# Pre-norm cross-attention followed by a capacity-limited top-two expert feed-forward layer

A Trainium2 kernel in raw Bass, and a series of changes to it. Each change is traced through the code, then its result is given.

`timeline` builds one list of (stage, index) entries for 16 batches of 8 head pairs, and the engines take their stages from it in list order. Weights and activations are split into a float32r head and a remainder: for most of them the activation engine writes the head and raises a `_hi` semaphore, then the vector engine writes the remainder and raises a `_lo` semaphore. The tensor engine waits on the `_lo` counts and multiplies into PSUM, where `bank` rotates banks 5 to 7 and waits for the semaphore of the stage that last used the bank. Raw weight pieces are staged in memory that later holds `v`, `prob` and `probt`, so writers of those buffers wait for a `split_lo` count. After attention, tokens are scattered by expert into a table, and a second phase reads them back expert by expert, runs the feed-forward products and adds the weighted rows to the output.

## The inputs

The reference program's inputs, by name, type and shape:

~~~text
x: float32 [16, 256, 256]
ctx_768: float32 [16, 256, 192]
L0_xattn_w_q: float32 [256, 1024]
L0_xattn_w_k: float32 [192, 1024]
L0_xattn_w_v: float32 [192, 1024]
L0_xattn_w_o: float32 [1024, 256]
L0_xattn_b_o: float32 [256]
L0_ffn_router_w: float32 [256, 8]
L0_ffn_router_b: float32 [8]
L0_ffn_w1: float32 [8, 256, 1024]
L0_ffn_b1: float32 [8, 1024]
L0_ffn_w2: float32 [8, 1024, 256]
L0_ffn_b2: float32 [8, 256]
~~~

## The kernel

This version passes the check below. Parts that the changes do not touch are left out, as marked.

~~~python
from contextlib import ExitStack
import concourse.bass as bass
from concourse import mybir
F32 = mybir.dt.float32
F32R = mybir.dt.float32r
BF16 = mybir.dt.bfloat16
I32 = mybir.dt.int32
ALU = mybir.AluOpType
ACT = mybir.ActivationFunctionType
AX = mybir.AxisListType
P = 128
B, S, D = 16, 256, 256
CD = 192
HD = 64
INNER = 1024
PAIRS = INNER // P
ST = S // P
DC = D // P
NE, HID = 8, 1024
HC = HID // P
N = B * S
CAP = -(-N * 5 // (NE * 4))
ET = CAP // P
EPS = 1e-5
SCALE = HD ** -0.5
BIG = 65536.0
ID, GATE = D, D + 1
ROW = D + 1 + NE
HALF = CAP // 2
STEPS = B * PAIRS
TURNS = -(-ET // 2)
TURN_AFTER = (3, 5, 7)
WSPLITS = 4
SPLITS = [(0, 0), (1, 0), (2, 0), (0, 1), (1, 1), (2, 1), (3, 0), (3, 1)]
assert len(TURN_AFTER) == TURNS and WSPLITS <= ET
assert CAP == ET * P and CAP % 2 == 0 and HALF <= 512
def timeline():
    out = [("ln1_stats", 0), ("ctx", 0), ("split", 0), ("ln1", 0), ("split", 1), ("xt", 0), ("q", 0), ("k", 0),
           ("split", 2), ("split", 3)]
    for i in range(STEPS + PAIRS):
        b, c = divmod(i, PAIRS)
        item = i // 2 + 1
        if i < STEPS:
            out += [("scores", i)]
        if 1 <= i <= STEPS:
            out += [("norm0", i - 1), ("norm1", i - 1)]
        if item < STEPS // 2:
            out += [("k" if i % 2 == 0 else "q", item)]
        if i < STEPS:
            out += [("exp1", i)]
        if 2 <= i < STEPS + 2:
            out += [("pv", i - 2)]
        if b == 0:
            out += {0: [("v", 0), ("v", 1), ("ln1_stats", 1), ("ctx", 1), ("split", 4)],
                    1: [("split", 5), ("split", 6), ("split", 7), ("ln1", 1)],
                    2: [("v", 2), ("xt", 1)],
                    3: [("v", 3)]}.get(c, [])
        if b + 1 < B:
            v_at = (1, 2, 5, 7) if b else (3, 4, 5, 7)
            if c == 0 and b:
                out += [("xt", b + 1)]
            if c in v_at:
                out += [("v", 4 * (b + 1) + v_at.index(c))]
        if 0 <= b - 1 < B - 1:
            out += {3: [("o", ST * (b - 1))], 4: [("o", ST * (b - 1) + 1), ("ln2_stats", b - 1)],
                    5: [("ln2", b - 1)], 6: [("x2t", b - 1)], 7: [("logits", b - 1)]}.get(c, [])
        if 0 <= b - 2 < B - 1:
            out += {0: [("gate", b - 2)], 1: [("rank", b - 2)], 2: [("pos", b - 2), ("slot", b - 2)],
                    3: [("pick", b - 2)]}.get(c, [])
        if b + 2 < B:
            out += {5: [("ln1_stats", b + 2)], 6: [("ln1", b + 2), ("ctx", b + 2)]}.get(c, [])
        if 1 <= i <= STEPS:
            out += [("turn", i - 1)]
    out += [("o", ST * B - 2), ("o", ST * B - 1)]
    out += [(stage, B - 1) for stage in ("ln2_stats", "ln2", "x2t", "logits", "gate", "rank", "pos", "slot", "pick")]
    return out
TIMELINE = timeline()
WORK_BANKS = 3
WORKS = [(s, n) for s, n in TIMELINE if s in ("xt", "q", "k", "v", "o", "x2t", "logits", "pos")]
WORK_READ = {"xt": "xt_lo", "q": "q_lo", "k": "k_lo", "v": "v_sb", "o": "x2", "x2t": "x2t_sb",
             "logits": "biased", "pos": "slots"}
def w_piece(w, cut):
    n = w.shape[1] // (WSPLITS // 2)
    return w[:, cut * n:(cut + 1) * n, :]
def build(nc, x, ctxt, wq, wk, wv, wo, bo, rw, rb, w1, b1, w2, b2, out_rows):
    es = ExitStack()
    with es:
        sems = {}
        def sem(name):
            if name not in sems:
                sems[name] = es.enter_context(nc.semaphore("s_" + name))
            return sems[name]
        def sb(stack, name, shape, dt=F32):
            return stack.enter_context(nc.sbuf_tensor(name, [P, *shape], dt))
        psum = es.enter_context(nc.psum_tensor("psum", [P, 8, 512], F32))
        table = nc.dram_tensor("slot_table", [NE * CAP, ROW], F32, kind="Internal").ap()
        ident = sb(es, "ident", [P])
        b1t = sb(es, "b1t", [NE, HC])
        first = ExitStack()
        wqh, wql = (sb(first, n, [DC, INNER], F32R) for n in ("wqh", "wql"))
# ... lines 101 to 162 left out
        rows = sb(late, "rows", [2, ET, ROW])
        rowi = sb(late, "rowi", [2, ET], I32)
        y = sb(late, "y", [2, ET, D])
        b2_all = sb(late, "b2_all", [NE, D])
        flat = lambda t: t.rearrange("p a b s -> p (a b s)")
        raw = [v[:, 0, 0, :], v[:, 0, 1, :], flat(prob[:, 1, :, :, :]), flat(probt[:, 0, :, :, :]),
               v[:, 1, 0, :], v[:, 1, 1, :], flat(prob[:, 2, :, :, :]), flat(probt[:, 1, :, :, :])]
        def pieces(at):
            which, half = SPLITS[at]
            if which == 3:
                part = slice(half * PAIRS // 2, (half + 1) * PAIRS // 2)
                return raw[at].rearrange("p (k n) -> p k n", k=PAIRS // 2), woh[:, part, :], wol[:, part, :]
            cols = slice(half * 512, (half + 1) * 512)
            return (raw[at].rearrange("p (k n) -> p k n", k=2), (wqh, wkh, wvh)[which][:, :, cols],
                    (wql, wkl, wvl)[which][:, :, cols])
        block = es.enter_context(nc.Block())
        def all_stored(eng):
            eng.wait_ge(sem("spare_clear"), 16)
            for r in range(2):
                eng.wait_ge(sem(f"x2_out{r}"), 16 * B // 2)
        ring3 = lambda n: n % 3
        @block.sync
        def _(sp):
            def load_x(b):
                if b >= 3:
                    sp.wait_ge(sem("x2"), ST * (b - 2))
                sp.dma_start(xin[:, ring3(b), :, :], x[b].rearrange("(t p) d -> p t d", p=P))\
                  .then_inc(sem(f"x_in{ring3(b)}"), 16)
            def load_ctx(b):
                if b >= 2:
                    sp.wait_ge(sem("ctx"), b - 1)
                cols = slice(b * S, (b + 1) * S)
                sp.dma_start(c0[:, b % 2, :], ctxt[0:P, cols]).then_inc(sem(f"ctx_in{b % 2}"), 16)
                for h in range(2):
                    sp.dma_start(c1[h * HD:(h + 1) * HD, b % 2, :], ctxt[P:CD, cols])\
                      .then_inc(sem(f"ctx_in{b % 2}"), 16)
            def load_piece(at):
                which, half = SPLITS[at]
                w, cols = (wq, wk, wv, wo)[which], slice(half * 512, (half + 1) * 512)
                dst = pieces(at)[0]
                if which == 0:
                    sp.dma_start(dst, w[:, cols].rearrange("(k p) n -> p k n", p=P)).then_inc(sem(f"w_in{at}"), 16)
                elif which == 3:
                    sp.dma_start(dst, w[cols, :].rearrange("(k p) n -> p k n", p=P)).then_inc(sem(f"w_in{at}"), 16)
                else:
                    sp.dma_start(dst[:, 0, :], w[0:P, cols]).then_inc(sem(f"w_in{at}"), 16)
                    for h in range(2):
                        sp.dma_start(dst[h * HD:(h + 1) * HD, 1, :], w[P:CD, cols]).then_inc(sem(f"w_in{at}"), 16)
            load_x(0)
            load_ctx(0)
            for at in range(3):
                load_piece(at)
            sp.dma_start(bo_all[:, :], bo.partition_broadcast(P)).then_inc(sem("const_in"), 16)
            load_piece(3)
            load_piece(4)
# ... lines 218 to 221 left out
            load_x(2)
            sp.dma_start(rb_all[:, :], rb.partition_broadcast(P)).then_inc(sem("const_in"), 16)
            sp.dma_start(rwt[:, :, :], rw.rearrange("(k p) n -> p k n", p=P)).then_inc(sem("const_in"), 16)
            sp.dma_start(b1t[:, :, :], b1).then_inc(sem("b1_in"), 16)
# ... lines 226 to 231 left out
            for b in range(B):
# ... lines 233 to 237 left out
                sp.dma_start(out_rows[b * S:(b + 1) * S, :].rearrange("(t p) d -> p t d", p=P),
                             x2[:, b % 2, :, :]).then_inc(sem(f"x2_out{b % 2}"), 16)
            sp.wait_ge(sem("q"), STEPS // 2)
            sp.wait_ge(sem("k"), STEPS // 2)
            sp.wait_ge(sem("v"), 4 * B)
            def load_w(e):
                if e >= 1:
                    sp.wait_ge(sem("wsplit_hi"), WSPLITS * e)
                    sp.wait_ge(sem("wsplit_lo"), WSPLITS * e)
                sp.dma_start(w1r[:, :, :], w1[e].rearrange("(k p) n -> p k n", p=P)).then_inc(sem("w1_in"), 16)
                sp.dma_start(w2r[:, :, :], w2[e].rearrange("(k p) n -> p k n", p=P)).then_inc(sem("w2_in"), 16)
            def load_rows(e):
                if e >= 2:
                    sp.wait_ge(sem("y"), ET * (e - 1))
                sp.dma_start(rows[:, e % 2, :, :],
                             table[e * CAP:(e + 1) * CAP, :].rearrange("(s p) w -> p s w", p=P))\
                  .then_inc(sem(f"rows_in{e % 2}"), 16)
# ... lines 255 to 257 left out
            load_rows(0)
            sp.dma_start(b2_all[:, :, :], b2.partition_broadcast(P)).then_inc(sem("b2_in"), 16)
            load_rows(1)
            for e in range(1, NE):
                load_w(e)
                if e + 1 < NE:
                    load_rows(e + 1)
            sp.wait_ge(sem("added"), 16 * ET * NE)
        @block.gpsimd
        def _(pool):
            done = [0]
            def link(ins):
                done[0] += 1
                ins.then_inc(sem("pool"), 1)
                pool.wait_ge(sem("pool"), done[0])
            def link_as(name, ins):
                ins.then_inc(sem(name), 1)
                told[name] = told.get(name, 0) + 1
                pool.wait_ge(sem(name), told[name])
            told = {}
            link(pool.memset(power[:, :], -0.5))
            link(pool.memset(ident[:, :], 0.0))
            link_as("ident", pool.affine_select(out=ident[:, :], in_=ident[:, :], compare_op=ALU.not_equal,
                                                fill=1.0, base=0, pattern=[[-1, P]], channel_multiplier=1))
            link_as("kzero", pool.memset(kh[HD:P, :, :, 0, :].bitcast(F32), 0.0))
            link_as("kzero", pool.memset(kh[0:HD, :, :, 1, :].bitcast(F32), 0.0))
            def ctx(b):
                p = b % 2
                pool.wait_ge(sem(f"ctx_in{p}"), 48 * (b // 2 + 1))
                if b >= 2:
                    pool.wait_ge(sem("k"), 4 * (b - 1))
                    pool.wait_ge(sem("v"), 4 * (b - 1))
                link(pool.tensor_copy(c1s[0:HD, p, :], c1[0:HD, p, :]))
                link(pool.tensor_copy(c1t[HD:P, :], c1[HD:P, p, :]))
                link(pool.tensor_copy(c0h[:, p, :], c0[:, p, :]))
                link(pool.tensor_tensor(c1s[HD:P, p, :], c1[HD:P, p, :], c1t[HD:P, :].bitcast(F32), ALU.subtract))
                link_as("ctx", pool.tensor_tensor(c0l[:, p, :], c0[:, p, :], c0h[:, p, :].bitcast(F32),
                                                  ALU.subtract))
            def inverse_root(which, n):
                pool.wait_ge(sem(f"{which}_var"), n + 1)
                if n >= 1:
                    pool.wait_ge(sem(which), n)
                root = rstd[which][:, :]
                link(pool.tensor_scalar(shifted[:, :], mean_var[which][:, :, 1], EPS, None, ALU.add))
                link(pool.tensor_tensor(root, shifted[:, :], power[:, :], ALU.pow))
                link(pool.tensor_tensor(newton[:, :], root, root, ALU.mult))
                link(pool.tensor_tensor(newton[:, :], newton[:, :], shifted[:, :], ALU.mult))
                link(pool.tensor_scalar(newton[:, :], newton[:, :], -0.5, 1.5, ALU.mult, ALU.add))
                link_as(f"{which}_rstd", pool.tensor_tensor(root, root, newton[:, :], ALU.mult))
            def ln1(b):
                pool.wait_ge(sem("const_in"), 48)
                pool.wait_ge(sem("ln1"), b + 1)
                for t in range(ST):
                    link_as("residual", pool.tensor_tensor(xin[:, ring3(b), t, :], xin[:, ring3(b), t, :],
                                                           bo_all[:, :], ALU.add))
            def constants():
                link(pool.memset(upto[:, :], 1.0))
                link(pool.affine_select(out=upto[:, :], in_=upto[:, :], compare_op=ALU.is_ge, fill=0.0, base=0,
                                        pattern=[[1, P]], channel_multiplier=-1))
                link(pool.memset(ones[:, :], 1.0))
                link(pool.memset(before[:, :], 0.0))
                link(pool.memset(lower[:, :, :], 1.0))
                link(pool.affine_select(out=lower[:, :, :], in_=lower[:, :, :], compare_op=ALU.is_gt, fill=0.0,
                                        base=0, pattern=[[1, NE], [-1, NE]], channel_multiplier=0))
                link(pool.iota(slot0i[:, :], pattern=[[CAP, NE]], base=-1, channel_multiplier=0))
                link(pool.iota(dumpi[:, :], pattern=[[P, ET]], base=N, channel_multiplier=1))
                link(pool.iota(toki[:, :], pattern=[[P, ST]], base=0, channel_multiplier=1))
                link(pool.tensor_copy(slot0[:, :], slot0i[:, :]))
                link(pool.tensor_copy(tok[:, :], toki[:, :]))
                link(pool.memset(blank[:, :, :], 0.0))
                link_as("blank", pool.tensor_copy(blank[:, :, ID], dumpi[:, :]))
            def slots(b):
                if b == 0:
                    pool.wait_ge(sem("table_clear"), 16 * NE)
                pool.wait_ge(sem("picks"), b + 1)
                for k in range(2):
                    for t in range(ST):
                        pool.indirect_dma_start(
                            out=table, out_offset=bass.IndirectOffsetOnAxis(ap=picki[:, b % 2, k, t:t + 1], axis=0),
                            in_=row[:, b % 2, t, :], in_offset=None, bounds_check=NE * CAP - 1,
                            oob_is_err=False).then_inc(sem("scatter"), 16)
                pool.wait_ge(sem("scatter"), 16 * 2 * ST * (b + 1))
            for stage, n in TIMELINE:
                if stage == "ctx":
                    ctx(n)
                if stage in ("ln1_stats", "ln2_stats"):
                    inverse_root(stage[:3], n)
                if stage == "ln1":
                    if n == 1:
                        constants()
                    ln1(n)
                if stage == "pick":
                    slots(n)
            all_stored(pool)
            for e in range(NE):
                pool.wait_ge(sem("rowi"), e + 1)
                if e >= 1:
                    pool.wait_ge(sem("added"), 16 * ET * e)
                for s in range(ET):
                    pool.wait_ge(sem("y"), ET * e + s + 1)
                    pool.indirect_dma_start(
                        out=out_rows, out_offset=bass.IndirectOffsetOnAxis(ap=rowi[:, e % 2, s:s + 1], axis=0),
                        in_=y[:, e % 2, s, :], in_offset=None, bounds_check=N + CAP - 1, oob_is_err=True,
                        compute_op=ALU.add).then_inc(sem("added"), 16)
        @block.tensor
        def _(pe):
            work = {w: n for n, w in enumerate(WORKS)}
            def bank(stage, n):
                at = work[stage, n]
                if at >= WORK_BANKS:
                    s, m = WORKS[at - WORK_BANKS]
                    pe.wait_ge(sem(WORK_READ[s]), m + 1)
                return psum[:, 5 + at % WORK_BANKS, :]
            def products(dst, terms):
                for j, (lhs, rhs) in enumerate(terms):
                    mm = pe.matmul(dst, lhs, rhs, start=(j == 0), stop=(j == len(terms) - 1))
                return mm
            def xt(b):
                dst = bank("xt", b)
                pe.wait_ge(sem("ln1"), b + 1)
                for k in range(DC):
                    for t in range(ST):
                        mm = pe.transpose(dst[:, k * S + t * P:k * S + (t + 1) * P],
                                          xn[:, t, k * P:(k + 1) * P], ident[:, :])
                mm.then_inc(sem("xt"), 1)
            def q(n):
                b, dst = n // 4, bank("q", n)
                pe.wait_ge(sem("xt_lo"), b + 1)
                if n in (0, 2):
                    pe.wait_ge(sem("split_lo"), 1 if n == 0 else 4)
                for cc in range(2):
                    cols = slice((n % 4 * 2 + cc) * P, (n % 4 * 2 + cc + 1) * P)
                    mm = products(dst[:, cc * S:(cc + 1) * S],
                                  [(w[:, k, cols], a[:, b % 2, k, :]) for k in range(DC)
                                   for w, a in ((wqh, xth), (wqh, xtl), (wql, xth))])
                mm.then_inc(sem("q"), 1)
            def k(n):
                b, dst = n // 4, bank("k", n)
                pe.wait_ge(sem("ctx"), b + 1)
                if n in (0, 2):
                    pe.wait_ge(sem("split_lo"), 2 if n == 0 else 5)
                for cc in range(2):
                    cols = slice((n % 4 * 2 + cc) * P, (n % 4 * 2 + cc + 1) * P)
                    mm = products(dst[:, cc * S:(cc + 1) * S],
                                  [(wkh[:, 0, cols], c0h[:, b % 2, :]), (wkh[:, 0, cols], c0l[:, b % 2, :]),
                                   (wkl[:, 0, cols], c0h[:, b % 2, :]), (wkh[:, 1, cols], c1s[:, b % 2, :]),
                                   (wkl[:, 1, cols], c1s[:, b % 2, :])])
                mm.then_inc(sem("k"), 1)
            def v_(n):
                b, half, t = n // 4, n % 4 // 2, n % 2
                dst = bank("v", n)
                pe.wait_ge(sem("ctx"), b + 1)
                if n in (0, 2):
                    pe.wait_ge(sem("split_lo"), 3 if n == 0 else 6)
                cols, tt = slice(half * 512, half * 512 + 512), slice(t * P, (t + 1) * P)
                products(dst, [(c0h[:, b % 2, tt], wvh[:, 0, cols]), (c0l[:, b % 2, tt], wvh[:, 0, cols]),
                               (c0h[:, b % 2, tt], wvl[:, 0, cols]), (c1s[:, b % 2, tt], wvh[:, 1, cols]),
                               (c1s[:, b % 2, tt], wvl[:, 1, cols])]).then_inc(sem("v"), 1)
            def scores(i):
                n, cc = i // 2, i % 2
                pe.wait_ge(sem("q_lo"), n + 1)
                pe.wait_ge(sem("k_lo"), n + 1)
                for qb in range(ST):
# ... lines 421 to 424 left out
                    products(psum[:, qb, :],
                             [(qh[:, n % 2, cc, cols], both(kh)), (qh[:, n % 2, cc, cols], both(kl)),
                              (ql[:, n % 2, cc, cols], both(kh))]).then_inc(sem("scores"), 1)
            def turn(i):
                for h in range(2):
                    if i >= 1:
                        pe.wait_ge(sem("probt"), 2 * (i - 1) + h + 1)
                    for qb in range(ST):
                        pe.wait_ge(sem("norm"), 2 * i + qb + 1)
                        for kb in range(ST):
                            mm = pe.transpose(psum[:, 2 + h, kb * S + qb * P:kb * S + (qb + 1) * P],
                                              prob[:, i % 3, qb, h, kb * P:(kb + 1) * P], ident[:, :])
                    mm.then_inc(sem("turn"), 1)
            def pv(i):
                b, c = divmod(i, PAIRS)
                pe.wait_ge(sem("v_sb"), 4 * b + (2 if c < PAIRS // 2 else 4))
                pe.wait_ge(sem("a_lo"), i)
                pe.wait_ge(sem("probt"), 2 * (i + 1))
                for h in range(2):
                    for kb in range(ST):
                        cols = slice((2 * c + h) * HD, (2 * c + h + 1) * HD)
                        mm = pe.matmul(psum[h * HD:(h + 1) * HD, 4, 0:S], v[:, b % 2, kb, cols],
                                       probt[:, i % 2, h, kb, :], start=(kb == 0), stop=(kb == ST - 1))
                mm.then_inc(sem("pv"), 1)
            def o(n):
                b, t = divmod(n, ST)
                dst, tt = bank("o", n), slice(t * P, (t + 1) * P)
                pe.wait_ge(sem("a_lo"), PAIRS * (b + 1))
                if n == 0:
                    pe.wait_ge(sem("split_lo"), 8)
                products(dst[:, 0:D], [(a[:, b % 2, c, tt], w[:, c, :]) for c in range(PAIRS)
                                       for a, w in ((ah, woh), (ah, wol), (al, woh))]).then_inc(sem("o"), 1)
            def x2t_(b):
                dst = bank("x2t", b)
                pe.wait_ge(sem("ln2"), b + 1)
                for k in range(DC):
                    for t in range(ST):
                        mm = pe.transpose(dst[:, k * S + t * P:k * S + (t + 1) * P],
                                          row[:, b % 2, t, k * P:(k + 1) * P], ident[:, :])
                mm.then_inc(sem("x2t"), 1)
            def logits(b):
                dst = bank("logits", b)
                pe.wait_ge(sem("x2t_sb"), b + 1)
                for t in range(ST):
                    mm = products(dst[:, t * NE:(t + 1) * NE],
                                  [(x2t[:, k, t * P:(t + 1) * P], rwt[:, k, :]) for k in range(DC)])
                mm.then_inc(sem("logits"), 1)
            def pos(b):
                dst = bank("pos", b)
                pe.wait_ge(sem("chosen"), b + 1)
                products(dst[:, 0:NE], [(upto[:, :], chosen[:, 0, :]), (ones[:, :], before[:, :])])
                products(dst[:, NE:2 * NE], [(upto[:, :], chosen[:, 1, :]), (ones[:, :], chosen[:, 0, :]),
                                             (ones[:, :], before[:, :])]).then_inc(sem("pos"), 1)
# ... lines 478 to 482 left out
            def turn_rows(e, u):
                pe.wait_ge(sem(f"rows_in{e % 2}"), 16 * (e // 2 + 1))
                at = TURNS * e + u
                if at >= 2:
                    pe.wait_ge(sem("buf_lo"), at - 1)
                for s in range(2 * u, min(2 * u + 2, ET)):
                    for kk in range(DC):
                        col = (s - 2 * u) * D + kk * P
                        mm = pe.transpose(psum[:, 6 + at % 2, col:col + P],
                                          rows[:, e % 2, s, kk * P:(kk + 1) * P], ident[:, :])
                mm.then_inc(sem("turn_rows"), 1)
# ... lines 494 to 533 left out
        def _(act):
            copy = lambda dst, src, **kw: act.activation(dst, src, ACT.Copy, **kw)
            def work_bank(stage, n):
                return psum[:, 5 + WORKS.index((stage, n)) % WORK_BANKS, :]
            def split(w):
                act.wait_ge(sem(f"w_in{w}"), 48 if SPLITS[w][0] in (1, 2) else 16)
                whole, head, _ = pieces(w)
                copy(head, whole).then_inc(sem("split_hi"), 1)
            def xt(b):
                act.wait_ge(sem("xt"), b + 1)
                if b >= 2:
                    act.wait_ge(sem("q"), 4 * (b - 1))
                copy(xth[:, b % 2, :, :], work_bank("xt", b).rearrange("p (k s) -> p k s", k=DC))\
                    .then_inc(sem("xt_hi"), 1)
            def q(n):
                act.wait_ge(sem("q"), n + 1)
                if n >= 2:
                    act.wait_ge(sem("scores"), 4 * (n - 1))
                copy(qh[:, n % 2, :, :], work_bank("q", n).rearrange("p (c s) -> p c s", c=2), scale=SCALE)\
                    .then_inc(sem("q_hi"), 1)
            def k(n):
                act.wait_ge(sem("k"), n + 1)
                if n >= 2:
                    act.wait_ge(sem("scores"), 4 * (n - 1))
                if n == 0:
                    act.wait_ge(sem("kzero"), 2)
                src = work_bank("k", n).rearrange("p (c s) -> p c s", c=2)
                for h in range(2):
                    rows_ = slice(h * HD, (h + 1) * HD)
                    last = copy(kh[rows_, n % 2, :, h, :], src[rows_, :, :])
                last.then_inc(sem("k_hi"), 1)
            def v_(n):
                b, half, t = n // 4, n % 4 // 2, n % 2
                act.wait_ge(sem("v"), n + 1)
                if n in (0, 1, 4):
                    act.wait_ge(sem("split_lo"), {0: 1, 1: 2, 4: 6}[n])
                if b >= 2:
                    act.wait_ge(sem("pv"), PAIRS * (b - 1))
                copy(v[:, b % 2, t, half * 512:half * 512 + 512], work_bank("v", n)).then_inc(sem("v_sb"), 1)
            def exps(i, qb):
                act.wait_ge(sem("max"), 2 * i + qb + 1)
                if i in (1, 2):
                    act.wait_ge(sem("split_lo"), 3 if i == 1 else 8)
                if i >= 3:
                    act.wait_ge(sem("turn"), 2 * (i - 2))
                for h in range(2):
                    last = act.activation(prob[:, i % 3, qb, h, :], psum[:, qb, h * S:(h + 1) * S], ACT.Exp,
                                          bias=negmax[:, i % 2, qb, h:h + 1],
                                          accum_out=total[:, i % 2, qb, h:h + 1])
                last.then_inc(sem("exp"), 1)
            def turn(i):
                if i in (0, 1):
                    act.wait_ge(sem("split_lo"), 4 if i == 0 else 8)
                for h in range(2):
                    act.wait_ge(sem("turn"), 2 * i + h + 1)
                    if i >= 2:
                        act.wait_ge(sem("pv"), i - 1)
                    copy(probt[:, i % 2, h, :, :], psum[:, 2 + h, :].rearrange("p (k s) -> p k s", k=ST))\
                        .then_inc(sem("probt"), 1)
            def pv(i):
                b, c = divmod(i, PAIRS)
                act.wait_ge(sem("pv"), i + 1)
                if b >= 2:
                    act.wait_ge(sem("o"), ST * (b - 1))
                copy(ah[:, b % 2, c, :], psum[:, 4, 0:S]).then_inc(sem("a_hi"), 1)
            def x2t_(b):
                act.wait_ge(sem("x2t"), b + 1)
                if b >= 1:
                    act.wait_ge(sem("logits"), b)
                copy(x2t[:, :, :], work_bank("x2t", b).rearrange("p (k s) -> p k s", k=DC))\
                    .then_inc(sem("x2t_sb"), 1)
            def gate(b):
                act.wait_ge(sem("shifted"), b + 1)
                act.activation(lexp[:, :, :], logit[:, :, :], ACT.Exp).then_inc(sem("gate_exp"), 1)
# ... lines 608 to 612 left out
            def split_w(e, piece):
                r, part, cut = e % 2, *divmod(piece, WSPLITS // 2)
                act.wait_ge(sem(("w1_in", "w2_in")[part]), 16 * (e + 1))
                if e >= 2:
                    act.wait_ge(sem("down"), ET * (e - 1))
                if e == 1 and piece == 0:
                    act.wait_ge(sem("slots"), B)
                    act.wait_ge(sem("scatter"), 16 * 2 * ST * B)
                    all_stored(act)
                copy(w_piece((w1h, w2h)[part][r], cut), w_piece((w1r, w2r)[part], cut))\
                    .then_inc(sem("wsplit_hi"), 1)
            def turn_rows(e, u):
                at, s0, s1 = TURNS * e + u, 2 * u, min(2 * u + 2, ET)
                act.wait_ge(sem("turn_rows"), at + 1)
                if e >= 2:
                    act.wait_ge(sem("up"), HC * (e - 1))
                src = psum[:, 6 + at % 2, :].rearrange("p (s k c) -> p k s c", k=DC, c=P)
                for kk in range(DC):
                    last = copy(bufh[:, e % 2, kk, s0 * P:s1 * P].rearrange("p (s c) -> p s c", c=P),
                                src[:, kk, 0:s1 - s0, :])
                last.then_inc(sem("buf_hi"), 1)
# ... lines 634 to 656 left out
        def _(dve):
            done = [0]
            def link(ins):
                done[0] += 1
                ins.then_inc(sem("dve"), 1)
                dve.wait_ge(sem("dve"), done[0])
            def work_bank(stage, n):
                return psum[:, 5 + WORKS.index((stage, n)) % WORK_BANKS, :]
            def rest_of(dst, whole, head):
                return dve.tensor_tensor(dst, whole, head.bitcast(F32), ALU.subtract)
            def ln_stats(which, n, src):
                if n >= 1:
                    dve.wait_ge(sem(f"{which}_rstd"), n)
                for t in range(ST):
                    last = dve.bn_stats(stats[:, t, :], src(t))
                link(last)
                for t in range(ST):
                    last = dve.bn_aggr(mean_var[which][:, t, :], stats[:, t, :])
                last.then_inc(sem(f"{which}_var"), 1)
            def ln_apply(which, n, src, dst):
                dve.wait_ge(sem(f"{which}_rstd"), n + 1)
                for t in range(ST):
                    last = dve.tensor_scalar(dst(t), src(t), mean_var[which][:, t, 0:1], rstd[which][:, t:t + 1],
                                             ALU.subtract, ALU.mult)
                last.then_inc(sem(which), 1)
            def split(w):
                dve.wait_ge(sem("split_hi"), w + 1)
                whole, head, rest_ = pieces(w)
                rest_of(rest_, whole, head).then_inc(sem("split_lo"), 1)
            def ln1_stats(b):
                dve.wait_ge(sem(f"x_in{ring3(b)}"), 16 * (b // 3 + 1))
                ln_stats("ln1", b, lambda t: xin[:, ring3(b), t, :])
            def ln1(b):
                if b >= 1:
                    dve.wait_ge(sem("xt"), b)
                ln_apply("ln1", b, lambda t: xin[:, ring3(b), t, :], lambda t: xn[:, t, :])
            def xt(b):
                dve.wait_ge(sem("xt_hi"), b + 1)
                rest_of(xtl[:, b % 2, :, :], work_bank("xt", b).rearrange("p (k s) -> p k s", k=DC),
                        xth[:, b % 2, :, :]).then_inc(sem("xt_lo"), 1)
            def q(n):
                dve.wait_ge(sem("q_hi"), n + 1)
                dve.scalar_tensor_tensor(ql[:, n % 2, :, :], work_bank("q", n).rearrange("p (c s) -> p c s", c=2),
                                         SCALE, qh[:, n % 2, :, :].bitcast(F32), ALU.mult, ALU.subtract)\
                   .then_inc(sem("q_lo"), 1)
            def k(n):
                dve.wait_ge(sem("k_hi"), n + 1)
                if n == 0:
                    dve.wait_ge(sem("kzero_lo"), 2)
                src = work_bank("k", n).rearrange("p (c s) -> p c s", c=2)
                for h in range(2):
                    r = slice(h * HD, (h + 1) * HD)
                    last = rest_of(kl[r, n % 2, :, h, :], src[r, :, :], kh[r, n % 2, :, h, :])
                last.then_inc(sem("k_lo"), 1)
            def scores(i):
                for qb in range(ST):
                    dve.wait_ge(sem("scores"), 2 * i + qb + 1)
                    dve.tensor_reduce(negmax[:, i % 2, qb, :], psum[:, qb, :].rearrange("p (h s) -> p h s", h=2),
                                      AX.X, ALU.max, negate=True).then_inc(sem("max"), 1)
            def norm(i, qb):
                dve.wait_ge(sem("exp"), 2 * i + qb + 1)
                link(dve.reciprocal(invtot[:, i % 2, qb, :], total[:, i % 2, qb, :]))
                for h in range(2):
                    last = dve.tensor_scalar(prob[:, i % 3, qb, h, :], prob[:, i % 3, qb, h, :],
                                             invtot[:, i % 2, qb, h:h + 1], None, ALU.mult)
                last.then_inc(sem("norm"), 1)
            def pv(i):
                b, c = divmod(i, PAIRS)
                dve.wait_ge(sem("a_hi"), i + 1)
                rest_of(al[:, b % 2, c, :], psum[:, 4, 0:S], ah[:, b % 2, c, :]).then_inc(sem("a_lo"), 1)
            def o(n):
                b, t = divmod(n, ST)
                dve.wait_ge(sem("o"), n + 1)
                if t == 0:
                    dve.wait_ge(sem("residual"), ST * (b + 1))
                    if b >= 2:
                        dve.wait_ge(sem(f"x2_out{b % 2}"), 16 * (b // 2))
                dve.tensor_tensor(x2[:, b % 2, t, :], work_bank("o", n)[:, 0:D], xin[:, ring3(b), t, :], ALU.add)\
                   .then_inc(sem("x2"), 1)
            def ln2_stats(b):
                dve.wait_ge(sem("x2"), ST * (b + 1))
                ln_stats("ln2", b, lambda t: x2[:, b % 2, t, :])
            def ln2(b):
                if b >= 2:
                    dve.wait_ge(sem("scatter"), 16 * 2 * ST * (b - 1))
                ln_apply("ln2", b, lambda t: x2[:, b % 2, t, :], lambda t: row[:, b % 2, t, 0:D])
            def logits(b):
                dve.wait_ge(sem("logits"), b + 1)
                if b == 0:
                    dve.wait_ge(sem("const_in"), 48)
# ... lines 747 to 754 left out
            def gate(b):
# ... lines 756 to 766 left out
                last.then_inc(sem("compared"), 1)
            def rank_(b):
                shape = [P, ST, NE, NE]
                dve.wait_ge(sem("compared"), b + 1)
                link(dve.tensor_tensor(equal[:, :, :, :], equal[:, :, :, :],
                                       lower[:, :, :].unsqueeze(1).to_broadcast(shape), ALU.mult))
                link(dve.tensor_tensor(above[:, :, :, :], above[:, :, :, :], equal[:, :, :, :], ALU.add))
                link(dve.tensor_reduce(rank[:, :, :], above[:, :, :, :], AX.X, ALU.add))
                dve.tensor_scalar(chosen[:, :, :], rank[:, :, :], 2.0, None, ALU.is_lt).then_inc(sem("chosen"), 1)
            def slot_(b):
                dve.wait_ge(sem("pos"), b + 1)
                count = work_bank("pos", b)[:, 0:ST * NE].rearrange("p (t e) -> p t e", t=ST)
# ... lines 779 to 785 left out
                dve.tensor_scalar(row[:, b % 2, :, ID], tok[:, :], float(b * S), None, ALU.add)
                dve.scalar_tensor_tensor(lowkey[:, :, :], slot[:, :, :], -BIG, valid[:, :, :], ALU.add, ALU.mult)
                dve.scalar_tensor_tensor(highkey[:, :, :], slot[:, :, :], 1.0, valid[:, :, :], ALU.add, ALU.mult)\
                   .then_inc(sem("keys"), 1)
            def pick_(b):
                dve.wait_ge(sem("keys"), b + 1)
                if b >= 2:
                    dve.wait_ge(sem("scatter"), 16 * 2 * ST * (b - 1))
                dve.tensor_reduce(pick[:, 0, :], lowkey[:, :, :], AX.X, ALU.min)
                link(dve.tensor_reduce(pick[:, 1, :], highkey[:, :, :], AX.X, ALU.max))
                dve.tensor_scalar(pick[:, 0, :], pick[:, 0, :], BIG, None, ALU.add)
                link(dve.tensor_scalar(pick[:, 1, :], pick[:, 1, :], -1.0, None, ALU.add))
                link(dve.tensor_tensor(same[:, 0, :], pick[:, 1, :], pick[:, 0, :], ALU.is_le))
                link(dve.scalar_tensor_tensor(pick[:, 1, :], same[:, 0, :], BIG, pick[:, 1, :], ALU.mult, ALU.add))
                dve.tensor_copy(picki[:, b % 2, :, :], pick[:, :, :]).then_inc(sem("picks"), 1)
            dve.memset(kl[HD:P, :, :, 0, :].bitcast(F32), 0.0).then_inc(sem("kzero_lo"), 1)
            dve.memset(kl[0:HD, :, :, 1, :].bitcast(F32), 0.0).then_inc(sem("kzero_lo"), 1)
            steps = dict(split=split, ln1=ln1, xt=xt, q=q, k=k, scores=scores, norm0=lambda i: norm(i, 0),
                         norm1=lambda i: norm(i, 1), pv=pv, o=o, ln1_stats=ln1_stats, ln2_stats=ln2_stats,
                         ln2=ln2, logits=logits, gate=gate, rank=rank_, slot=slot_, pick=pick_)
            for stage, n in TIMELINE:
                if stage in steps:
                    steps[stage](n)
            def split_w(e, piece):
                r, part, cut = e % 2, *divmod(piece, WSPLITS // 2)
                dve.wait_ge(sem("wsplit_hi"), WSPLITS * e + piece + 1)
                rest_of(w_piece((w1l, w2l)[part][r], cut), w_piece((w1r, w2r)[part], cut),
                        w_piece((w1h, w2h)[part][r], cut)).then_inc(sem("wsplit_lo"), 1)
            def turn_rows(e, u):
                at, s0, s1 = TURNS * e + u, 2 * u, min(2 * u + 2, ET)
                dve.wait_ge(sem("buf_hi"), at + 1)
                src = psum[:, 6 + at % 2, :].rearrange("p (s k c) -> p k s c", k=DC, c=P)
                for kk in range(DC):
                    part = lambda a: a[:, e % 2, kk, s0 * P:s1 * P].rearrange("p (s c) -> p s c", c=P)
                    last = rest_of(part(bufl), src[:, kk, 0:s1 - s0, :], part(bufh))
                last.then_inc(sem("buf_lo"), 1)
            def row_numbers(e):
                dve.wait_ge(sem(f"rows_in{e % 2}"), 16 * (e // 2 + 1))
                if e >= 2:
                    dve.wait_ge(sem("added"), 16 * ET * (e - 1))
                dve.tensor_copy(rowi[:, e % 2, :], rows[:, e % 2, :, ID]).then_inc(sem("rowi"), 1)
            def split_hid(at):
                j = at % HC
                dve.wait_ge(sem("gelu"), at + 1)
                if j == 0 and at:
                    dve.wait_ge(sem("down"), ET * (at // HC))
                dve.tensor_copy(hidh[:, j, :], hid[:, at % 2, :]).then_inc(sem("hid_hi"), 1)
                dve.wait_ge(sem("hid_hi"), at + 1)
                rest_of(hidl[:, j, :], hid[:, at % 2, :], hidh[:, j, :]).then_inc(sem("hid_lo"), 1)
            def weigh(e, s):
                dve.wait_ge(sem("down"), ET * e + s + 1)
                if e >= 2 and s == 0:
                    dve.wait_ge(sem("added"), 16 * ET * (e - 1))
                link(dve.tensor_tensor(y[:, e % 2, s, :], psum[:, 4 + (ET * e + s) % 2, 0:D], b2_all[:, e, :], ALU.add))
                dve.tensor_scalar(y[:, e % 2, s, :], y[:, e % 2, s, :], rows[:, e % 2, s, GATE + e:GATE + e + 1],
                                  None, ALU.mult).then_inc(sem("y"), 1)
# ... lines 842 to 857 left out
def kernel(x, ctx_768, L0_xattn_w_q, L0_xattn_w_k, L0_xattn_w_v, L0_xattn_w_o, L0_xattn_b_o,
# ... lines 859 to 872 left out
    for name, a in ins.items():
        a = np.ascontiguousarray(a)
        arrays[f"in_{name}"] = a
        args.append(nc.dram_tensor(f"in_{name}", a.shape, F32, kind="ExternalInput").ap())
    args.append(nc.dram_tensor("out_rows", (N + CAP, D), F32, kind="ExternalOutput").ap())
# ... lines 878 to 881 left out
~~~

## The check

Each version is built for the chip and then run in the instruction-level simulator with its race detector on. The run must end, and the outputs must be finite and agree with the reference within bounds. A version can fail by a data race (a PSUM bank conflict among them), a semaphore race, a deadlock, NaN or inf, wrong values, a read of memory that it has not written, or a refusal by the build. The simulator fills memory that was never written with NaN and refuses most reads of bytes that still belong to an earlier tile.

## Change 1, to the kernel above

This one passes the check and is taken as given; a later change starts from it.

~~~diff
--- before.py
+++ after.py
@@ -52,15 +52,12 @@
             out += [("pv", i - 2)]
         if b == 0:
             out += {0: [("v", 0), ("v", 1), ("ln1_stats", 1), ("ctx", 1), ("split", 4)],
-                    1: [("split", 5), ("split", 6), ("split", 7), ("ln1", 1)],
-                    2: [("v", 2), ("xt", 1)],
+                    1: [("split", 5), ("split", 6), ("split", 7), ("ln1", 1)], 2: [("v", 2), ("xt", 1)],
                     3: [("v", 3)]}.get(c, [])
         if b + 1 < B:
-            v_at = (1, 2, 5, 7) if b else (3, 4, 5, 7)
-            if c == 0 and b:
-                out += [("xt", b + 1)]
-            if c in v_at:
-                out += [("v", 4 * (b + 1) + v_at.index(c))]
+            out += {0: [("xt", b + 1)] if b else [], 1 if b else 3: [("v", 4 * b + 4)],
+                    2 if b else 4: [("v", 4 * b + 5)], 5: [("v", 4 * b + 6)],
+                    7: [("v", 4 * b + 7)]}.get(c, [])
         if 0 <= b - 1 < B - 1:
             out += {3: [("o", ST * (b - 1))], 4: [("o", ST * (b - 1) + 1), ("ln2_stats", b - 1)],
                     5: [("ln2", b - 1)], 6: [("x2t", b - 1)], 7: [("logits", b - 1)]}.get(c, [])
~~~

## Change 2, on top of change 1

~~~diff
--- before.py
+++ after.py
@@ -32,28 +32,31 @@
 TURN_AFTER = (3, 5, 7)
 WSPLITS = 4
 SPLITS = [(0, 0), (1, 0), (2, 0), (0, 1), (1, 1), (2, 1), (3, 0), (3, 1)]
-assert len(TURN_AFTER) == TURNS and WSPLITS <= ET
 assert CAP == ET * P and CAP % 2 == 0 and HALF <= 512
 def timeline():
-    out = [("ln1_stats", 0), ("ctx", 0), ("split", 0), ("ln1", 0), ("split", 1), ("xt", 0), ("q", 0), ("k", 0),
-           ("split", 2), ("split", 3)]
-    for i in range(STEPS + PAIRS):
+    out = [("ln1_stats", 0), ("ctx", 0), ("ln1", 0), ("xt", 0), ("split", 0), ("q", 0),
+           ("split", 1), ("k", 0), ("split", 2)]
+    for i in range(STEPS + 2 * PAIRS):
         b, c = divmod(i, PAIRS)
+        live = i < STEPS
         item = i // 2 + 1
-        if i < STEPS:
+        if live:
             out += [("scores", i)]
-        if 1 <= i <= STEPS:
-            out += [("norm0", i - 1), ("norm1", i - 1)]
+        if 1 <= i < STEPS + 1:
+            out += [("norm0", i - 1)]
+        if 1 <= i < STEPS + 1:
+            out += [("norm1", i - 1)]
         if item < STEPS // 2:
             out += [("k" if i % 2 == 0 else "q", item)]
-        if i < STEPS:
+        if live:
             out += [("exp1", i)]
         if 2 <= i < STEPS + 2:
             out += [("pv", i - 2)]
         if b == 0:
-            out += {0: [("v", 0), ("v", 1), ("ln1_stats", 1), ("ctx", 1), ("split", 4)],
-                    1: [("split", 5), ("split", 6), ("split", 7), ("ln1", 1)], 2: [("v", 2), ("xt", 1)],
-                    3: [("v", 3)]}.get(c, [])
+            out += {0: [("v", 0), ("split", 3), ("v", 1)],
+                    1: [("split", 4), ("split", 5), ("v", 2), ("v", 3), ("ln1_stats", 1), ("ctx", 1),
+                        ("split", 6), ("split", 7), ("ln1", 1)],
+                    2: [("xt", 1)]}.get(c, [])
         if b + 1 < B:
             out += {0: [("xt", b + 1)] if b else [], 1 if b else 3: [("v", 4 * b + 4)],
                     2 if b else 4: [("v", 4 * b + 5)], 5: [("v", 4 * b + 6)],
@@ -66,20 +69,20 @@
                     3: [("pick", b - 2)]}.get(c, [])
         if b + 2 < B:
             out += {5: [("ln1_stats", b + 2)], 6: [("ln1", b + 2), ("ctx", b + 2)]}.get(c, [])
-        if 1 <= i <= STEPS:
+        if 1 <= i < STEPS + 1:
             out += [("turn", i - 1)]
     out += [("o", ST * B - 2), ("o", ST * B - 1)]
     out += [(stage, B - 1) for stage in ("ln2_stats", "ln2", "x2t", "logits", "gate", "rank", "pos", "slot", "pick")]
     return out
+def w_piece(w, cut):
+    n = w.shape[1] // (WSPLITS // 2)
+    return w[:, cut * n:(cut + 1) * n, :]
 TIMELINE = timeline()
 WORK_BANKS = 3
 WORKS = [(s, n) for s, n in TIMELINE if s in ("xt", "q", "k", "v", "o", "x2t", "logits", "pos")]
 WORK_READ = {"xt": "xt_lo", "q": "q_lo", "k": "k_lo", "v": "v_sb", "o": "x2", "x2t": "x2t_sb",
              "logits": "biased", "pos": "slots"}
-def w_piece(w, cut):
-    n = w.shape[1] // (WSPLITS // 2)
-    return w[:, cut * n:(cut + 1) * n, :]
-def build(nc, x, ctxt, wq, wk, wv, wo, bo, rw, rb, w1, b1, w2, b2, out_rows):
+def build(nc, x, ctxt, wq, wk, wv, wo, bo, rw, rb, w1, b1, w2, b2, out):
     es = ExitStack()
     with es:
         sems = {}
@@ -172,6 +175,7 @@
             cols = slice(half * 512, (half + 1) * 512)
             return (raw[at].rearrange("p (k n) -> p k n", k=2), (wqh, wkh, wvh)[which][:, :, cols],
                     (wql, wkl, wvl)[which][:, :, cols])
+        out_rows = out
         block = es.enter_context(nc.Block())
         def all_stored(eng):
             eng.wait_ge(sem("spare_clear"), 16)
@@ -276,8 +280,9 @@
             link(pool.memset(ident[:, :], 0.0))
             link_as("ident", pool.affine_select(out=ident[:, :], in_=ident[:, :], compare_op=ALU.not_equal,
                                                 fill=1.0, base=0, pattern=[[-1, P]], channel_multiplier=1))
-            link_as("kzero", pool.memset(kh[HD:P, :, :, 0, :].bitcast(F32), 0.0))
-            link_as("kzero", pool.memset(kh[0:HD, :, :, 1, :].bitcast(F32), 0.0))
+            for t in (kh, kl):
+                link_as("kzero", pool.memset(t[HD:P, :, :, 0, :].bitcast(F32), 0.0))
+                link_as("kzero", pool.memset(t[0:HD, :, :, 1, :].bitcast(F32), 0.0))
             def ctx(b):
                 p = b % 2
                 pool.wait_ge(sem(f"ctx_in{p}"), 48 * (b // 2 + 1))
@@ -334,6 +339,7 @@
                             in_=row[:, b % 2, t, :], in_offset=None, bounds_check=NE * CAP - 1,
                             oob_is_err=False).then_inc(sem("scatter"), 16)
                 pool.wait_ge(sem("scatter"), 16 * 2 * ST * (b + 1))
+            did = set()
             for stage, n in TIMELINE:
                 if stage == "ctx":
                     ctx(n)
@@ -553,7 +559,7 @@
                 if n >= 2:
                     act.wait_ge(sem("scores"), 4 * (n - 1))
                 if n == 0:
-                    act.wait_ge(sem("kzero"), 2)
+                    act.wait_ge(sem("kzero"), 4)
                 src = work_bank("k", n).rearrange("p (c s) -> p c s", c=2)
                 for h in range(2):
                     rows_ = slice(h * HD, (h + 1) * HD)
@@ -699,7 +705,7 @@
             def k(n):
                 dve.wait_ge(sem("k_hi"), n + 1)
                 if n == 0:
-                    dve.wait_ge(sem("kzero_lo"), 2)
+                    dve.wait_ge(sem("kzero"), 4)
                 src = work_bank("k", n).rearrange("p (c s) -> p c s", c=2)
                 for h in range(2):
                     r = slice(h * HD, (h + 1) * HD)
@@ -795,11 +801,8 @@
                 link(dve.tensor_tensor(same[:, 0, :], pick[:, 1, :], pick[:, 0, :], ALU.is_le))
                 link(dve.scalar_tensor_tensor(pick[:, 1, :], same[:, 0, :], BIG, pick[:, 1, :], ALU.mult, ALU.add))
                 dve.tensor_copy(picki[:, b % 2, :, :], pick[:, :, :]).then_inc(sem("picks"), 1)
-            dve.memset(kl[HD:P, :, :, 0, :].bitcast(F32), 0.0).then_inc(sem("kzero_lo"), 1)
-            dve.memset(kl[0:HD, :, :, 1, :].bitcast(F32), 0.0).then_inc(sem("kzero_lo"), 1)
-            steps = dict(split=split, ln1=ln1, xt=xt, q=q, k=k, scores=scores, norm0=lambda i: norm(i, 0),
-                         norm1=lambda i: norm(i, 1), pv=pv, o=o, ln1_stats=ln1_stats, ln2_stats=ln2_stats,
-                         ln2=ln2, logits=logits, gate=gate, rank=rank_, slot=slot_, pick=pick_)
+            steps = dict(split=split, ln1=ln1, xt=xt, q=q, k=k, scores=scores, norm0=lambda i: norm(i, 0), norm1=lambda i: norm(i, 1), pv=pv, o=o,
+                         ln1_stats=ln1_stats, ln2_stats=ln2_stats, ln2=ln2, logits=logits, gate=gate, rank=rank_, slot=slot_, pick=pick_)
             for stage, n in TIMELINE:
                 if stage in steps:
                     steps[stage](n)
~~~

The change reorders the opening `split` and `v` entries of `timeline`, extends its loop, moves the `kl` zeroing to the pool engine under `kzero`, and renames an argument of `build`. Two things are to be checked: whether every `split_lo` count awaited is reached by splits listed ahead of the waiter, and whether `kzero` reaches 4 and orders all four memsets before `kh` and `kl` are used.

Splits 0 to 2 stand in the opening list, 3 in step 0, and 4 to 7 in step 1, each once and in order, so `split_hi` matches the vector engine's `w + 1`. On `split_lo`, `q(0)` needs 1, `k(0)` 2 and `v_(0)` 3, each listed after that many splits. `("v", 2)` needs 6 and follows splits 4 and 5. `k(2)` needs 5 in step 2, and `q(2)` needs 4 in step 3. `exps(1, qb)` needs 3, `turn(0)` needs 4, and `exps(2, qb)` and `turn(1)` need 8 in step 2, after split 7. The added loop steps have `b` of 17 and meet no condition.

The pool loop `for t in (kh, kl)` issues four `link_as("kzero", ...)`, so the count reaches 4. The activation engine waits for 4 before its first copy into `kh`. The vector engine waits for `k_hi` and for 4 before its first write to `kl`. The copies fill the halves that the memsets leave alone, and `scores` waits for `k_lo`, so all four memsets are complete before it reads.

Verdict: it passes the check.

Result: the version passed the check.

## Change 3, to the kernel above

~~~diff
--- before.py
+++ after.py
@@ -32,21 +32,23 @@
 TURN_AFTER = (3, 5, 7)
 WSPLITS = 4
 SPLITS = [(0, 0), (1, 0), (2, 0), (0, 1), (1, 1), (2, 1), (3, 0), (3, 1)]
-assert len(TURN_AFTER) == TURNS and WSPLITS <= ET
 assert CAP == ET * P and CAP % 2 == 0 and HALF <= 512
 def timeline():
-    out = [("ln1_stats", 0), ("ctx", 0), ("split", 0), ("ln1", 0), ("split", 1), ("xt", 0), ("q", 0), ("k", 0),
-           ("split", 2), ("split", 3)]
-    for i in range(STEPS + PAIRS):
+    out = [("ln1_stats", 0), ("ctx", 0), ("ln1", 0), ("xt", 0), ("split", 0), ("q", 0),
+           ("split", 1), ("k", 0), ("split", 2)]
+    for i in range(STEPS + 2 * PAIRS):
         b, c = divmod(i, PAIRS)
+        live = i < STEPS
         item = i // 2 + 1
-        if i < STEPS:
+        if live:
             out += [("scores", i)]
-        if 1 <= i <= STEPS:
-            out += [("norm0", i - 1), ("norm1", i - 1)]
+        if 1 <= i < STEPS + 1:
+            out += [("norm0", i - 1)]
+        if 1 <= i < STEPS + 1:
+            out += [("norm1", i - 1)]
         if item < STEPS // 2:
             out += [("k" if i % 2 == 0 else "q", item)]
-        if i < STEPS:
+        if live:
             out += [("exp1", i)]
         if 2 <= i < STEPS + 2:
             out += [("pv", i - 2)]
~~~

The change reorders the opening list of `timeline`, shortens it to end at `("split", 2)`, lengthens the loop, restates its conditions and drops an assert. Two things are to be checked: whether added steps past `STEPS + PAIRS` append no entries, and whether each index of `SPLITS` occurs once and in order in `TIMELINE`, so that the `split_hi` and `split_lo` counts awaited are reached.

`range(STEPS + 2 * PAIRS)` adds steps 136 to 143, where `b` is 17. `i` is beyond 130, `item` is at least 69 against 64, `b - 1` and `b - 2` are 16 and 15 against a limit of 15, and `b + 1` exceeds `B`. These steps append nothing.

The opening list ends at `("split", 2)`, and the `b == 0` dict continues with split 4 in step 0 and 5, 6, 7 in step 1. Index 3 is absent. The activation engine's splits 0, 1, 2 and 4 raise `split_hi` to 4, but the vector engine's `split(4)` waits for `w + 1`, which is 5.

The fifth increment belongs to `("split", 5)`, listed behind the exponentials of step 1. `exps(1, 0)` waits for `max` to reach 3. `scores(0)` gave 2, and the third comes from the vector engine's `scores(1)`, listed behind `split(4)`. Each engine waits for the other.

Seven splits could never satisfy `split(7)`, which needs 8, either. The second half of `wqh` is also never built, but its reader `q(2)` is in step 3, behind this circle.

Verdict: it deadlocks.

Result: the version deadlocked.

~~~text
DeadlockException: Deadlock detected!
simulate(): machine quiescent with 35 timeline(s) still parked — deadlock:
  core 0 I-10839: parked on SemWait { wait: SyncWait { sync_type: semaphore, id: 178, ant_name: Some("s_max"), wait_mode: sem_ge_imm, wait_value: Some(3), wait_reg: None }, receive_overhead_ns: 4 }
  core 0 I-14153: parked on SemWait { wait: SyncWait { sync_type: semaphore, id: 175, ant_name: Some("s_split_hi"), wait_mode: sem_ge_imm, wait_value: Some(5), wait_reg: None }, receive_overhead_ns: 7 }
  core 0 I-14155: parked on DeviceAcquire { device: Engine { engine: DVE, component: WAIT_STAGE }, role: OTHER, parts: DeviceParts { mask: 65535, mode: 0 } }
  core 0 I-14157: parked on DeviceAcquire { device: Engine { engine: DVE, component: WAIT_STAGE }, role: OTHER, parts: DeviceParts { mask: 65535, mode: 0 } }
[cut]
~~~

## Change 4, on top of change 2

~~~diff
--- before.py
+++ after.py
@@ -34,8 +34,8 @@
 SPLITS = [(0, 0), (1, 0), (2, 0), (0, 1), (1, 1), (2, 1), (3, 0), (3, 1)]
 assert CAP == ET * P and CAP % 2 == 0 and HALF <= 512
 def timeline():
-    out = [("ln1_stats", 0), ("ctx", 0), ("ln1", 0), ("xt", 0), ("split", 0), ("q", 0),
-           ("split", 1), ("k", 0), ("split", 2)]
+    out = [("ln1_stats", 0), ("ctx", 0), ("split", 0), ("ln1", 0), ("split", 1), ("xt", 0), ("q", 0), ("k", 0),
+           ("split", 2), ("split", 3)]
     for i in range(STEPS + 2 * PAIRS):
         b, c = divmod(i, PAIRS)
         live = i < STEPS
@@ -53,10 +53,9 @@
         if 2 <= i < STEPS + 2:
             out += [("pv", i - 2)]
         if b == 0:
-            out += {0: [("v", 0), ("split", 3), ("v", 1)],
-                    1: [("split", 4), ("split", 5), ("v", 2), ("v", 3), ("ln1_stats", 1), ("ctx", 1),
-                        ("split", 6), ("split", 7), ("ln1", 1)],
-                    2: [("xt", 1)]}.get(c, [])
+            out += {0: [("v", 0), ("v", 1), ("ln1_stats", 1), ("ctx", 1), ("split", 4)],
+                    1: [("split", 5), ("split", 6), ("split", 7), ("ln1", 1)], 2: [("v", 2), ("xt", 1)],
+                    3: [("v", 3)]}.get(c, [])
         if b + 1 < B:
             out += {0: [("xt", b + 1)] if b else [], 1 if b else 3: [("v", 4 * b + 4)],
                     2 if b else 4: [("v", 4 * b + 5)], 5: [("v", 4 * b + 6)],
@@ -280,9 +279,8 @@
             link(pool.memset(ident[:, :], 0.0))
             link_as("ident", pool.affine_select(out=ident[:, :], in_=ident[:, :], compare_op=ALU.not_equal,
                                                 fill=1.0, base=0, pattern=[[-1, P]], channel_multiplier=1))
-            for t in (kh, kl):
-                link_as("kzero", pool.memset(t[HD:P, :, :, 0, :].bitcast(F32), 0.0))
-                link_as("kzero", pool.memset(t[0:HD, :, :, 1, :].bitcast(F32), 0.0))
+            link_as("kzero", pool.memset(kh[HD:P, :, :, 0, :].bitcast(F32), 0.0))
+            link_as("kzero", pool.memset(kh[0:HD, :, :, 1, :].bitcast(F32), 0.0))
             def ctx(b):
                 p = b % 2
                 pool.wait_ge(sem(f"ctx_in{p}"), 48 * (b // 2 + 1))
@@ -346,7 +344,8 @@
                 if stage in ("ln1_stats", "ln2_stats"):
                     inverse_root(stage[:3], n)
                 if stage == "ln1":
-                    if n == 1:
+                    if n == 1 and "c" not in did:
+                        did.add("c")
                         constants()
                     ln1(n)
                 if stage == "pick":
@@ -559,7 +558,7 @@
                 if n >= 2:
                     act.wait_ge(sem("scores"), 4 * (n - 1))
                 if n == 0:
-                    act.wait_ge(sem("kzero"), 4)
+                    act.wait_ge(sem("kzero"), 2)
                 src = work_bank("k", n).rearrange("p (c s) -> p c s", c=2)
                 for h in range(2):
                     rows_ = slice(h * HD, (h + 1) * HD)
@@ -705,7 +704,7 @@
             def k(n):
                 dve.wait_ge(sem("k_hi"), n + 1)
                 if n == 0:
-                    dve.wait_ge(sem("kzero"), 4)
+                    dve.wait_ge(sem("kzero_lo"), 2)
                 src = work_bank("k", n).rearrange("p (c s) -> p c s", c=2)
                 for h in range(2):
                     r = slice(h * HD, (h + 1) * HD)
@@ -801,6 +800,8 @@
                 link(dve.tensor_tensor(same[:, 0, :], pick[:, 1, :], pick[:, 0, :], ALU.is_le))
                 link(dve.scalar_tensor_tensor(pick[:, 1, :], same[:, 0, :], BIG, pick[:, 1, :], ALU.mult, ALU.add))
                 dve.tensor_copy(picki[:, b % 2, :, :], pick[:, :, :]).then_inc(sem("picks"), 1)
+            dve.memset(kl[HD:P, :, :, 0, :].bitcast(F32), 0.0).then_inc(sem("kzero_lo"), 1)
+            dve.memset(kl[0:HD, :, :, 1, :].bitcast(F32), 0.0).then_inc(sem("kzero_lo"), 1)
             steps = dict(split=split, ln1=ln1, xt=xt, q=q, k=k, scores=scores, norm0=lambda i: norm(i, 0), norm1=lambda i: norm(i, 1), pv=pv, o=o,
                          ln1_stats=ln1_stats, ln2_stats=ln2_stats, ln2=ln2, logits=logits, gate=gate, rank=rank_, slot=slot_, pick=pick_)
             for stage, n in TIMELINE:
~~~

The change restores the earlier opening order and first-batch entries in `timeline`, returns the `kl` memsets to the vector engine under `kzero_lo`, and guards `constants` with `did`. Two things are to be checked: whether the opening list and the `b == 0` dict together name each split once, ahead of its `split_lo` waiters, and whether `kzero` and `kzero_lo` each reach the 2 awaited in `k(0)`.

The opening list names splits 0, 1, 2 and 3; the `b == 0` dict names 4 in step 0 and 5, 6, 7 in step 1. That is eight entries, each once and ascending, so the vector engine's wait for `split_hi` at `w + 1` meets the activation engine's count. `q(0)`, `k(0)` and `v_(0)` need `split_lo` at 1, 2 and 3. Splits 0 and 1 precede `q` and `k`, and split 2 precedes step 0. `k(2)` in step 2 needs 5, given by split 4. `v_(2)` in step 2 needs 6, given by split 5. `exps(2, qb)` and `turn(1)`, also step 2, need 8, given by split 7 in step 1.

The pool engine issues two `link_as("kzero", ...)` on `kh`, and the activation engine's `k(0)` waits for 2. The vector engine issues two memsets of `kl` on `kzero_lo` before its `TIMELINE` loop, and its `k(0)` waits for 2. Both counts are met exactly, and `scores` follows through `k_lo`.

`did` is an empty set before the pool loop, and `("ln1", 1)` occurs once, so `constants()` still runs once.

Verdict: it passes the check.

Result: the version passed the check.

## Change 5, on top of change 2

~~~diff
--- before.py
+++ after.py
@@ -32,10 +32,11 @@
 TURN_AFTER = (3, 5, 7)
 WSPLITS = 4
 SPLITS = [(0, 0), (1, 0), (2, 0), (0, 1), (1, 1), (2, 1), (3, 0), (3, 1)]
+assert len(TURN_AFTER) == TURNS and WSPLITS <= ET
 assert CAP == ET * P and CAP % 2 == 0 and HALF <= 512
 def timeline():
-    out = [("ln1_stats", 0), ("ctx", 0), ("ln1", 0), ("xt", 0), ("split", 0), ("q", 0),
-           ("split", 1), ("k", 0), ("split", 2)]
+    out = [("ln1_stats", 0), ("ctx", 0), ("split", 0), ("ln1", 0), ("split", 1), ("xt", 0), ("q", 0), ("k", 0),
+           ("split", 2), ("split", 3)]
     for i in range(STEPS + 2 * PAIRS):
         b, c = divmod(i, PAIRS)
         live = i < STEPS
@@ -53,10 +54,9 @@
         if 2 <= i < STEPS + 2:
             out += [("pv", i - 2)]
         if b == 0:
-            out += {0: [("v", 0), ("split", 3), ("v", 1)],
-                    1: [("split", 4), ("split", 5), ("v", 2), ("v", 3), ("ln1_stats", 1), ("ctx", 1),
-                        ("split", 6), ("split", 7), ("ln1", 1)],
-                    2: [("xt", 1)]}.get(c, [])
+            out += {0: [("v", 0), ("v", 1), ("ln1_stats", 1), ("ctx", 1), ("split", 4)],
+                    1: [("split", 5), ("split", 6), ("split", 7), ("ln1", 1)], 2: [("v", 2), ("xt", 1)],
+                    3: [("v", 3)]}.get(c, [])
         if b + 1 < B:
             out += {0: [("xt", b + 1)] if b else [], 1 if b else 3: [("v", 4 * b + 4)],
                     2 if b else 4: [("v", 4 * b + 5)], 5: [("v", 4 * b + 6)],
@@ -280,9 +280,8 @@
             link(pool.memset(ident[:, :], 0.0))
             link_as("ident", pool.affine_select(out=ident[:, :], in_=ident[:, :], compare_op=ALU.not_equal,
                                                 fill=1.0, base=0, pattern=[[-1, P]], channel_multiplier=1))
-            for t in (kh, kl):
-                link_as("kzero", pool.memset(t[HD:P, :, :, 0, :].bitcast(F32), 0.0))
-                link_as("kzero", pool.memset(t[0:HD, :, :, 1, :].bitcast(F32), 0.0))
+            link_as("kzero", pool.memset(kh[HD:P, :, :, 0, :].bitcast(F32), 0.0))
+            link_as("kzero", pool.memset(kh[0:HD, :, :, 1, :].bitcast(F32), 0.0))
             def ctx(b):
                 p = b % 2
                 pool.wait_ge(sem(f"ctx_in{p}"), 48 * (b // 2 + 1))
@@ -346,7 +345,8 @@
                 if stage in ("ln1_stats", "ln2_stats"):
                     inverse_root(stage[:3], n)
                 if stage == "ln1":
-                    if n == 1:
+                    if n == 1 and "c" not in did:
+                        did.add("c")
                         constants()
                     ln1(n)
                 if stage == "pick":
@@ -559,7 +559,7 @@
                 if n >= 2:
                     act.wait_ge(sem("scores"), 4 * (n - 1))
                 if n == 0:
-                    act.wait_ge(sem("kzero"), 4)
+                    act.wait_ge(sem("kzero"), 2)
                 src = work_bank("k", n).rearrange("p (c s) -> p c s", c=2)
                 for h in range(2):
                     rows_ = slice(h * HD, (h + 1) * HD)
@@ -705,7 +705,7 @@
             def k(n):
                 dve.wait_ge(sem("k_hi"), n + 1)
                 if n == 0:
-                    dve.wait_ge(sem("kzero"), 4)
+                    dve.wait_ge(sem("kzero_lo"), 2)
                 src = work_bank("k", n).rearrange("p (c s) -> p c s", c=2)
                 for h in range(2):
                     r = slice(h * HD, (h + 1) * HD)
@@ -801,6 +801,8 @@
                 link(dve.tensor_tensor(same[:, 0, :], pick[:, 1, :], pick[:, 0, :], ALU.is_le))
                 link(dve.scalar_tensor_tensor(pick[:, 1, :], same[:, 0, :], BIG, pick[:, 1, :], ALU.mult, ALU.add))
                 dve.tensor_copy(picki[:, b % 2, :, :], pick[:, :, :]).then_inc(sem("picks"), 1)
+            dve.memset(kl[HD:P, :, :, 0, :].bitcast(F32), 0.0).then_inc(sem("kzero_lo"), 1)
+            dve.memset(kl[0:HD, :, :, 1, :].bitcast(F32), 0.0).then_inc(sem("kzero_lo"), 1)
             steps = dict(split=split, ln1=ln1, xt=xt, q=q, k=k, scores=scores, norm0=lambda i: norm(i, 0), norm1=lambda i: norm(i, 1), pv=pv, o=o,
                          ln1_stats=ln1_stats, ln2_stats=ln2_stats, ln2=ln2, logits=logits, gate=gate, rank=rank_, slot=slot_, pick=pick_)
             for stage, n in TIMELINE:
~~~

The change reinstates the assert on `TURN_AFTER` and `WSPLITS`, puts splits 0 to 3 back in the opening list, moves the `kl` zeroing to the vector engine, and guards `constants` with `did`. Two things are to be checked: whether the `kl` memsets precede the waits on `kzero_lo` in the vector engine's order, and whether `TIMELINE` lists every split once, before the stages needing its `split_lo` count.

The two `dve.memset` calls on `kl` stand directly above `steps = dict(`, so they are issued before any stage of the `TIMELINE` loop. Each adds 1 to `kzero_lo`, and `k(0)` on the same engine waits for 2 before its `rest_of` writes the other halves of `kl`. The Trainium skill's page "PSUM — Partial Sum Buffer" states that VectorE queues are strict FIFO, so the memsets are not held behind that wait. On the pool engine two `kh` memsets bring `kzero` to 2, the value the activation engine's `k(0)` awaits.

The opening list holds splits 0 to 3, step 0 holds 4, and step 1 holds 5 to 7, with no index repeated. The `split_lo` waits of `q(0)`, `k(0)` and `v_(0)` are 1, 2 and 3, covered by the opening list. In step 2, `k(2)` needs 5, `v_(2)` 6, and `exps(2, qb)` and `turn(1)` 8; all eight splits are listed by the end of step 1.

The assert compares 3 entries of `TURN_AFTER` with `TURNS` of 3, and `WSPLITS` of 4 with `ET` of 5, so it holds. `constants()` runs at the single `("ln1", 1)`.

Verdict: it passes the check.

Result: the version passed the check.

## Change 6, on top of change 2

~~~diff
--- before.py
+++ after.py
@@ -346,7 +346,8 @@
                 if stage in ("ln1_stats", "ln2_stats"):
                     inverse_root(stage[:3], n)
                 if stage == "ln1":
-                    if n == 1:
+                    if n == 1 and "c" not in did:
+                        did.add("c")
                         constants()
                     ln1(n)
                 if stage == "pick":
@@ -440,7 +441,7 @@
                     mm.then_inc(sem("turn"), 1)
             def pv(i):
                 b, c = divmod(i, PAIRS)
-                pe.wait_ge(sem("v_sb"), 4 * b + (2 if c < PAIRS // 2 else 4))
+                pe.wait_ge(sem("v_sb"), 4 * (b + 1))
                 pe.wait_ge(sem("a_lo"), i)
                 pe.wait_ge(sem("probt"), 2 * (i + 1))
                 for h in range(2):
~~~

The change makes `pv` on the tensor engine wait for all four `v_sb` increments of its batch whatever `c` is, and guards the call to `constants` with the set `did`. Two things are to be checked: whether all four `v` entries of a batch come before its first `pv` in `TIMELINE`, and whether the `pv` counts that the activation engine's `v_` awaits are reachable without those copies.

In the version it starts from, `v` 0 and 1 are listed in step 0 and `v` 2 and 3 in step 1. `("pv", 0)` is appended in step 2 and now waits for `v_sb` at 4, which those four copies give. `v` 4 to 7 stand in steps 3, 4, 5 and 7, and `("pv", 8)`, needing 8, is in step 10. For `b` of 2 and above, the four entries are in steps 1, 2, 5 and 7 of the batch before, and the first `pv` of `b` is in step `8 * b + 2`. Each wait looks back in the list.

The activation engine's `v_` waits for `pv` at `PAIRS * (b - 1)`. For `b` of 2, `("v", 8)` is in step 9 and needs 8; `("pv", 7)` is in step 9 too, ahead of it. `pv(7)` is of batch 0 and needs `v_sb` at 4. In general the counted `pv` steps need at most `4 * (b - 1)` copies, and the waiting copy has index `4 * b` or more, so no circle forms.

`did` is empty when the single `("ln1", 1)` arrives, so `constants()` runs once.

Verdict: it passes the check.

Result: the version passed the check.
